# A change to a kernel

A Trainium2 kernel in raw Bass. Each change is traced through the code before it is run; then its result is given, and at the end why.

## The inputs

From the reference program:

~~~python
kernel_name = 'mk_macaron_d1_jaxref_r4_230e6f'
~~~

The reference program's inputs, by name, type and shape:

~~~text
L0_attn_X: float32 [1, 4096, 256]
L0_attn_Wq: float32 [256, 256]
L0_attn_Wk: float32 [256, 256]
L0_attn_Wv: float32 [256, 256]
L0_attn_Wo: float32 [256, 256]
L0_attn_We: float32 [32, 256]
L0_ffn_w_gate: float32 [704, 256]
L0_ffn_w_up: float32 [704, 256]
L0_ffn_w_down: float32 [256, 704]
~~~

## The kernel

This version passes the check below. Parts that the changes do not touch are left out, as marked.

~~~python
from contextlib import ExitStack, contextmanager
import numpy as np
import concourse.bass as bass
from concourse import mybir
F32 = mybir.dt.float32
F32R = mybir.dt.float32r
I32 = mybir.dt.int32
ALU = mybir.AluOpType
ACT = mybir.ActivationFunctionType
AX = mybir.AxisListType
P = 128
T = 4096
TT = T // P
D = 256
KD = D // P
H = 16
DK = D // H
DE = D // 8
I = 704
# ... lines 20 to 22 left out
BLK = 16
QB = 512
NQB = T // QB
KT = T // P
QT = QB // P
KB = T // 512
STEPS = H * NQB
# ... lines 30 to 32 left out
class Chain:
    def __init__(self, eng, sem):
        self.eng, self.sem, self.base, self.n = eng, sem, 0, 0
# ... lines 36 to 38 left out
    def settle(self):
        if not is_first(self.base) or self.n:
            self.eng.wait_ge(self.sem, self.base + self.n)
# ... lines 42 to 65 left out
def blocks_of(ap):
    return ap.rearrange("p (b i) -> p b i", i=BLK)
# ... lines 68 to 75 left out
def weights_phase(nc, sem, weights, ident, x_all, x_in, stats, out_w):
    wg, wu, wd, wq, wk, wv, wo, we = weights
    with ExitStack() as ctx:
        sb = lambda name, shape, dt=F32: ctx.enter_context(nc.sbuf_tensor(name, shape, dt))
        GT, UT = 6, 5
# ... lines 81 to 89 left out
        ps = [ctx.enter_context(nc.psum_tensor(f"w_ps{n}", [P, 1024], F32)) for n in range(2)]
# ... lines 91 to 111 left out
        def gate_up_units(m, tiles, col):
            for k in range(KD):
                turns = [(raw[m][:, t * D + k * P:t * D + (k + 1) * P], P, t * P) for t in range(tiles)]
                cols = slice(col, col + tiles * P)
# ... lines 116 to 124 left out
        def turned(u):
            part = ps[u % 2][:, 0:units[u][2]]
            return part.rearrange("p (a b) -> p a b", a=KD) if units[u][0] == 7 else part
        with nc.Block() as block:
            @block.sync
            def _(sp):
                gate_up = raw[0][:, :].rearrange("p (t d) -> p t d", d=D)
                rest = I - (GT - 1) * P
                sp.dma_start(gate_up[:, 0:GT - 1, :], wg[0:(GT - 1) * P, :].rearrange("(t p) d -> p t d", p=P)).then_inc(w_loaded[0], 16)
                sp.dma_start(gate_up[0:rest, GT - 1, :], wg[(GT - 1) * P:I, :]).then_inc(w_loaded[0], 16)
                sp.dma_start(gate_up[rest:P, GT - 1, :], wu[0:P - rest, :]).then_inc(w_loaded[0], 16)
                sp.dma_start(raw[1][:, :].rearrange("p (t d) -> p t d", d=D), wu[P - rest:I, :].rearrange("(t p) d -> p t d", p=P)).then_inc(w_loaded[1], 16)
                sp.dma_start(raw[2][:, :].rearrange("p (r i) -> p r i", r=KD)[:, :, 0:I], wd.rearrange("(r p) i -> p r i", p=P)).then_inc(w_loaded[2], 16)
# ... lines 138 to 142 left out
            def _(pool):
# ... lines 144 to 147 left out
                pool.memset(raw[2][:, :].rearrange("p (r i) -> p r i", r=KD)[:, :, I:IP], 0.0).then_inc(pad_ready, 1)
                pool.memset(around[:, 0:1], -MAGIC).then_inc(pad_ready, 1)
                pool.memset(around[:, 1:2], MAGIC).then_inc(pad_ready, 1)
                for name in ("e_hi", "e_lo"):
                    pool.memset(out_w[name][:, :, DE:P].bitcast(F32), 0.0).then_inc(pad_ready, 1)
                for m in range(2):
# ... lines 154 to 158 left out
                    pool.tensor_tensor(blocks_of(raw[m][:, :]), blocks_of(xn[m][:, :]), spread(scale[m], NB[m]), ALU.mult).then_inc(w_back, 1)
# ... lines 160 to 164 left out
                pool.tensor_tensor(blocks_of(raw[2][:, RIGHT]), blocks_of(xn[2][:, RIGHT]), spread(right_scale, IP // BLK), ALU.mult).then_inc(down_back, 1)
            @block.vector
            def _(dve):
# ... lines 168 to 201 left out
                dve.tensor_tensor(blocks_of(raw[2][:, LEFT]), blocks_of(xn[2][:, LEFT]), spread(scale_sb[2][:, 0:IP // BLK], IP // BLK), ALU.mult).then_inc(down_back, 1)
# ... lines 203 to 277 left out
def ffn_phase(nc, sem, tag, x_all, norm, ident, reload, w, out, saves, x_spill):
    stats, mean, var, tmp, rstd, root = norm
    with ExitStack() as ctx:
        sb = lambda name, shape, dt=F32: ctx.enter_context(nc.sbuf_tensor(name + tag, shape, dt))
        pb = lambda name, shape: ctx.enter_context(nc.psum_tensor(name + tag, shape, F32))
        sm = lambda name: sem(name + tag)
        J, JP = D + I, D + IP
        NX, NJ = D // BLK, (D + I) // BLK
        xc, sg = sb("xc", [P, D]), sb("sg", [P, I])
        src, xn, step, dst = [[sb(f"{name}{n}", [P, width]) for n in range(2)] for name, width in [("src", J), ("xn", J), ("step", J), ("dst", JP)]]
        scale = [sb(f"scale{n}", [P, NJ]) for n in range(2)]
        around = sb("around", [P, 2])
        xt_hi, xt_lo = sb("xt_hi", [P, KD, P], F32R), sb("xt_lo", [P, KD, P], F32R)
        ht_hi, ht_lo = [[sb(f"ht_{part}{n}", [P, KI, P], F32R) for n in range(2)] for part in ("hi", "lo")]
# ... lines 292 to 303 left out
        norm_chain, joint_chain, pool_chain, filled = sm("norm_chain"), sm("joint_chain"), sm("pool_chain"), sm("filled")
# ... lines 305 to 312 left out
        def run(eng, rounds, chains=()):
            first, last = 4, TT - 6
# ... lines 315 to 327 left out
        with nc.Block() as block:
            @block.sync
            def _(sp):
# ... lines 331 to 336 left out
                else:
                    for dst_dram, part in saves[0]:
                        sp.dma_start(dst_dram, part[:, :, :].bitcast(F32)).then_inc(saves[1], 16)
# ... lines 340 to 345 left out
            def _(pool):
# ... lines 347 to 349 left out
                for n in range(2):
                    pool.memset(dst[n][:, J:JP], 0.0).then_inc(filled, 1)
                def joint_back(t, n):
                    lo, hi = blocks_at(t)
                    cols = slice(lo * BLK, hi * BLK)
# ... lines 355 to 361 left out
                    pool.tensor_tensor(blocks_of(dst[n][:, cols]), blocks_of(xn[n][:, cols]), spread(scale[n][:, lo:hi], hi - lo), ALU.mult).then_inc(q_ready, 1)
# ... lines 363 to 369 left out
            def _(dve):
# ... lines 371 to 376 left out
                def x_lo(t):
# ... lines 378 to 380 left out
                    dve.tensor_tensor(xt_lo[:, :, :].rearrange("p a b -> p (a b)"), xt_ps[:, 0:D],
                                      xt_hi[:, :, :].rearrange("p a b -> p (a b)").bitcast(F32), ALU.subtract).then_inc(xlo_ready, 1)
# ... lines 383 to 398 left out
                def joint_max(t, n):
                    lo, hi = blocks_at(t)
# ... lines 401 to 405 left out
                def joint_scale(t, n):
                    lo, hi = blocks_at(t)
# ... lines 408 to 411 left out
                def joint_inverse(t, n):
                    lo, hi = blocks_at(t)
                    chain.settle()
                    chain.step(dve.reciprocal(inv[n][:, lo:hi], scale[n][:, lo:hi]))
                def joint_power(t, n):
                    lo, hi = blocks_at(t)
                    cols = slice(lo * BLK, hi * BLK)
# ... lines 419 to 442 left out
                def joint_back(t, n):
                    cols = slice(D, J)
# ... lines 445 to 448 left out
                    dve.tensor_tensor(blocks_of(dst[n][:, cols]), blocks_of(xn[n][:, cols]), spread(scale[n][:, NX:NJ], NJ - NX), ALU.mult).then_inc(last_q, 1)
# ... lines 450 to 482 left out
            def _(act):
# ... lines 484 to 493 left out
                def rounder(t, n):
                    lo, hi = blocks_at(t)
                    part = step[n][:, lo * BLK:hi * BLK]
                    act.wait_ge(power_ready, t + X_LEAD + 1)
                    act.activation(part, part, ACT.Relu, scale=MAGIC, bias=around[:, 0:1]).then_inc(above_ready, 1)
                    act.wait_ge(above_ready, t + X_LEAD + 1)
                    act.activation(part, part, ACT.Identity, bias=around[:, 1:2]).then_inc(step_ready, 1)
                def x_hi(t):
# ... lines 502 to 504 left out
                    act.activation(xt_hi[:, :, :].rearrange("p a b -> p (a b)"), xt_ps[:, 0:D], ACT.Copy).then_inc(xhi_ready, 1)
# ... lines 506 to 546 left out
            def _(pe):
# ... lines 548 to 554 left out
                def gate_up(t):
# ... lines 556 to 558 left out
                    for j in range(0, 2 * I, 512):
                        cols = slice(j, min(j + 512, 2 * I))
# ... lines 561 to 599 left out
                run(pe, rounds)
                def tail(last):
                    turn_h(last - 2, last % 2)
                    down(last - 3)
                    turn_h(last - 1, 1 - last % 2)
                    down(last - 2)
                    turn_h(last, last % 2)
# ... lines 607 to 613 stand in the diff
def half_rows(r, first, count):
    return slice(r * HALF + first, r * HALF + first + count)
def every_other(rows, r):
    return rows.rearrange("d (b two c) -> two d b c", two=2, c=P)[r]
def in_blocks(rows):
    return rows.bitcast(F32).rearrange("d (b c) -> d b c", c=P)
class First:
# ... lines 621 to 629 stand in the diff
        eng.dma_start(in_blocks(self.key_a[half_rows(r, 0, DE), cols]), every_other(self.scratch["c_key"][0:DE, tokens], r)).then_inc(self.keys_loaded[j], 16)
    def load_keys(self, eng, j, r):
        width = T // 2 // PIECES
        cols, tokens = slice(j * width, (j + 1) * width), slice(2 * j * width, 2 * (j + 1) * width)
        eng.dma_start(in_blocks(self.key_a[half_rows(r, DE, DK), cols]), every_other(self.scratch["k"][0:DK, 0, tokens], r)).then_inc(self.keys_loaded[j], 16)
    def load_queries(self, eng, t, r):
        cols = slice(t * QB, (t + 1) * QB)
        eng.dma_start(self.query_a[half_rows(r, 0, DE), cols].bitcast(F32), self.scratch["c_query"][0:DE, cols]).then_inc(self.queries_loaded[t], 16)
        eng.dma_start(self.query_a[half_rows(r, DE, DK), cols].bitcast(F32), self.scratch["q"][0:DK, 1, cols]).then_inc(self.queries_loaded[t], 16)
def projection_phase(nc, sem, x_all, norm, ident, w, v_all, scratch, x_spilled, first):
    stats, mean, var, tmp, rstd, root = norm
    with ExitStack() as ctx:
        sb = lambda name, shape, dt=F32: ctx.enter_context(nc.sbuf_tensor(name, shape, dt))
        xh = sb("p_xh", [P, QT, D])
        xt_hi, xt_lo = first.xt_hi, first.xt_lo
        s_hi, s_lo = [[sb(f"p_s_{part}{n}", [P, 6, QB], F32R) for n in range(2)] for part in ("hi", "lo")]
        xt_ps = ctx.enter_context(nc.psum_tensor("p_xt_ps", [P, KD, QB], F32))
        out_ps = ctx.enter_context(nc.psum_tensor("p_out_ps", [P, 6, 512], F32))
        chain, var_ready, root_ready, rstd_ready = sem("p_chain"), sem("p_var_ready"), sem("p_root_ready"), sem("p_rstd_ready")
        xh_ready, xt_ready, xhi_ready, xlo_ready = sem("p_xh_ready"), sem("p_xt_ready"), sem("p_xhi_ready"), sem("p_xlo_ready")
        out_ready, hi_ready, lo_ready, v_copied = sem("p_out_ready"), sem("p_hi_ready"), sem("p_lo_ready"), sem("p_v_copied")
        saved = [sem(f"p_saved{n}") for n in range(2)]
        PROD = [("q", 0, 0), ("q", P, 1), ("k", 0, 2), ("k", P, 3), ("e", 0, 4)]
        V_BANKS = [5, 1]
        SPLITS = [(0, SCALE, 0), (1, SCALE, 1), (2, 1.0, 2), (3, 1.0, 3), (4, 1.0, 4), (4, 0.1, 5)]
        SPLIT_BY = [1, 2, 3, 4, 6]
        NS = len(SPLITS)
        SAVES = 12
        NEXT_AFTER = 3
# ... lines 659 to 686 stand in the diff
                        for r in range(2):
                            first.load_key_positions(sp, j, r)
                            first.load_keys(sp, j, r)
                    elif b in (3, 5):
                        t = b // 2 - 1
                        wait_for_block(t)
                        for r in range(2):
                            first.load_queries(sp, t, r)
                for n in range(2):
                    sp.wait_ge(saved[n], 16 * SAVES * NQB // 2)
                sp.wait_ge(x_spilled, 16 * TT)
            @block.vector
            def _(dve):
# ... lines 700 to 702 left out
                def x_norm(b):
                    if not is_first(b):
                        dve.wait_ge(xt_ready, b)
                    for j in range(QT):
# ... lines 707 to 710 left out
                def x_lo(b, n):
                    dve.wait_ge(xhi_ready, b + 1)
                    dve.tensor_tensor(xt_lo[n], xt_ps[:, :, :], xt_hi[n].bitcast(F32), ALU.subtract).then_inc(xlo_ready, 1)
                def body(b, n):
                    if b >= 2:
                        dve.wait_ge(saved[n], 8 * SAVES * (b - n))
                    if has_next(b):
                        x_norm(b + 1)
                    for i, (bank, scale, slot) in enumerate(SPLITS):
                        if i == NEXT_AFTER and has_next(b):
                            x_lo(b + 1, (b + 1) % KEPT)
                        dve.wait_ge(hi_ready, NS * b + i + 1)
# ... lines 723 to 726 left out
                for b in range(NQB):
                    body(b, b % 2)
            @block.scalar
            def _(act):
                act.wait_ge(var_ready, 1)
                act.activation(root, var, ACT.Sqrt).then_inc(root_ready, 1)
                def x_hi(b, n):
                    act.wait_ge(xt_ready, b + 1)
                    if b >= KEPT:
                        act.wait_ge(out_ready, OUT[b - KEPT + 1])
                    act.activation(xt_hi[n], xt_ps[:, :, :], ACT.Copy).then_inc(xhi_ready, 1)
                def body(b, n):
                    if b >= 2:
                        act.wait_ge(saved[n], 8 * SAVES * (b - n))
                    for i, (bank, scale, slot) in enumerate(SPLITS):
                        if i == NEXT_AFTER and has_next(b):
                            x_hi(b + 1, (b + 1) % KEPT)
                        act.wait_ge(out_ready, OUT[b] + bank + 1)
# ... lines 745 to 750 stand in the diff
                        act.wait_ge(out_ready, OUT[b] + len(PROD) + 1 + v)
                        for i in range(2):
                            last = act.activation(v_all[:, :, b * QT + 2 * v + i, :],
                                                  out_ps[:, bank, i * D:(i + 1) * D].rearrange("p (h i) -> p h i", h=H), ACT.Copy)
                        last.then_inc(v_copied, 1)
                x_hi(0, 0)
                for b in range(NQB):
                    body(b, b % 2)
            @block.tensor
            def _(pe):
                def turn(b):
# ... lines 762 to 764 left out
                    for k in range(KD):
                        for j in range(QT):
                            last = pe.transpose(xt_ps[:, k, j * P:(j + 1) * P], xh[:, j, k * P:(k + 1) * P], ident[:, :])
                    last.then_inc(xt_ready, 1)
                def body(b, n):
                    pe.wait_ge(xlo_ready, b + 1)
                    for name, col, bank in PROD:
                        if bank == NEXT_AFTER and has_next(b):
                            turn(b + 1)
                        if not is_first(b):
                            pe.wait_ge(lo_ready, NS * (b - 1) + SPLIT_BY[bank])
                            if bank == V_BANKS[1] and b <= NQB - KEPT:
                                pe.wait_ge(v_copied, 2 * b)
                        cols = slice(col, col + P)
# ... lines 779 to 784 left out
                    for v, bank in enumerate(V_BANKS):
                        if v == 1:
                            pe.wait_ge(lo_ready, NS * b + SPLIT_BY[bank])
# ... lines 788 to 798 left out
GROUP = 4
PAIRS = KT // 2
NG = PAIRS // GROUP
UNITS = QT * KB
# ... lines 803 to 806 left out
def group_of_waves():
    waves, ended, tiles, products, count = [], [], [0, 0], [0, 0], 0
# ... lines 809 to 819 left out
        wave.sort(key=lambda item: item[1] is None or item[3] == 0)
# ... lines 821 to 828 left out
A_ROWS = DE + DK
KEY_PIECES = 4
M_ROW = 2 * DK
class Sums:
    ROWS = DK + 1
    def __init__(self, nc, ctx, sem, inverses, at):
        sb = lambda name, shape: ctx.enter_context(nc.sbuf_tensor(name, shape, F32))
# ... lines 836 to 849 left out
    def spread_inverse(self, sp, s):
        sp.wait_ge(self.inv_saved, 16 * (s + 1))
        sp.dma_start(self.wide[:, :], self.inverses[bass.ds(s, 1), :].to_broadcast([DK, QB])).then_inc(self.spread, 16)
    def store(self, sp, head, block, stored):
        first = head * DK % P
        sp.dma_start(self.at[first:first + DK, head * DK // P, block], self.wide[:, :]).then_inc(stored, 16)
    def add_halves(self, eng, s):
        upper = 32 + self.ROWS
        eng.wait_ge(self.ot_ready, s + 2)
        eng.tensor_copy(self.half[:, :], self.ot[2 * 32:2 * 32 + upper, :]).then_inc(self.moved, 1)
        eng.wait_ge(self.moved, s + 1)
        eng.tensor_tensor(self.ot[0:upper, :], self.ot[0:upper, :], self.half[:, :], ALU.add).then_inc(self.half_ready, 1)
        eng.wait_ge(self.half_ready, s + 1)
    def add_quarters(self, eng, s):
        eng.tensor_copy(self.quarter[:, :], self.ot[32:32 + self.ROWS, :]).then_inc(self.quarter_ready, 1)
        eng.wait_ge(self.quarter_ready, s + 1)
        eng.tensor_tensor(self.total[:, :], self.ot[0:self.ROWS, :], self.quarter[:, :], ALU.add).then_inc(self.total_ready, 1)
    def invert(self, eng, s):
        eng.wait_ge(self.few_loaded, 16 * (s + 1))
        eng.reciprocal(self.few[:, :], self.few[:, :]).then_inc(self.inv_ready, 1)
    def multiply(self, eng, s):
        eng.wait_ge(self.spread, 16 * (s + 1))
        eng.tensor_tensor(self.wide[:, :], self.total[0:DK, :], self.wide[:, :], ALU.mult).then_inc(self.result_ready, 1)
def attention_phase(nc, sem, ident, v_all, scratch, sums, first_keys, probs, reload, first, area, w):
    with ExitStack() as ctx:
        sb = lambda name, shape, dt=F32: ctx.enter_context(nc.sbuf_tensor(name, shape, dt))
        key_a, key_b = [[keys, sb(f"key_{name}1", [P, T // 2], F32R)] for keys, name in zip(first_keys, "ab")]
        query_a, query_c = first.query_a, sb("query_c", [P, T], F32R)
        key_c, query_b = area[:, 2 * QB:2 * QB + T // 2], [area[:, AREA - QB:AREA], area[:, 0:QB]]
        vh = [sb(f"vh{n}", [P, KT, 32]) for n in range(2)]
        tops = [sb(f"tops{n}", [P, QT, KB]) for n in range(2)]
        neg_max = [sb(f"neg_max{n}", [P, QT], F32R) for n in range(2)]
        fine = [ctx.enter_context(nc.psum_tensor(f"fine{n}", [P, 2, QB], F32)) for n in range(2)]
        coarse = [ctx.enter_context(nc.psum_tensor(f"coarse{n}", [P, 512], F32)) for n in range(COARSE)]
# ... lines 884 to 890 stand in the diff
        def channels(head):
            return slice(head * DK, (head + 1) * DK)
        def both_parts(name, head):
            return scratch[name][channels(head)].rearrange("d two t -> (d two) t")
# ... lines 895 to 908 stand in the diff
        coarse_ready, tops_ready, neg_ready = sem("coarse_ready"), sem("tops_ready"), sem("neg_ready")
        TILES = 2 * PAIRS
# ... lines 911 to 918 stand in the diff
                head, block = divmod(s, NQB)
                body(s, s % 2, head % 2, head // 2, NQB - block)
        def coarse_bank(t, idx):
            return coarse[(UNITS * t + idx) % COARSE][:, :]
        def within(s):
            return not isinstance(s, int) or s < STEPS
        with nc.Block() as block:
# ... lines 926 to 932 stand in the diff
                for n in range(2):
                    link(pool.memset(vh[n][:, :, :], 0.0))
                    link(pool.memset(vh[n][:, :, DK:DK + 1], 1.0))
                def load_v(n, head):
                    pool.tensor_copy(vh[n][:, :, 0:DK], v_all[:, head, :, :]).then_inc(v_ready, 1)
                    pool.wait_ge(v_ready, head + 1)
# ... lines 939 to 943 left out
                pool.wait_ge(late_copied, LATE)
# ... lines 945 to 948 left out
                for s in range(1, STEPS - 1):
                    combine(s)
                    head, block = divmod(s, NQB)
                    if block == 0 and head + 1 < H:
# ... lines 953 to 955 left out
            def _(sp):
                def load_keys_b(n, head, r):
                    sp.dma_start(in_blocks(key_b[n][half_rows(r, 0, M_ROW), :]), every_other(both_parts("k", head), r)).then_inc(kb_loaded[n], 16)
                def load_keys_a(n, head, r):
                    sp.dma_start(in_blocks(key_a[n][half_rows(r, DE, DK), :]), every_other(scratch["k"][channels(head), 0, :], r)).then_inc(k_loaded[n], 16)
                def load_keys(n, head, piece):
                    if piece < 2:
                        load_keys_a(n, head, piece)
                    elif piece < KEY_PIECES:
                        load_keys_b(n, head, piece - 2)
                def load_queries_b(s):
                    for r in range(2):
                        sp.dma_start(query_b[s % 2][half_rows(r, 0, M_ROW), :].bitcast(F32),
                                     both_parts("q", s // NQB)[:, tokens(s)]).then_inc(qb_loaded[s % 2], 16)
                def load_max(s, n):
                    sp.wait_ge(neg_ready, s + 1)
                    with nc.allow_non_contiguous_dma(reason="the maxima lie one to a partition"):
                        for r in range(2):
# ... lines 974 to 992 stand in the diff
                        sp.wait_ge(sums.stored, 16 * (s - 2))
                    if within(s + 1):
                        load_queries_b(s + 1)
                    if s >= 2:
                        sums.spread_inverse(sp, s - 2)
                        sp.wait_ge(sums.result_ready, s - 1)
                    if s >= 1:
                        sums.copy_sum(sp, s - 1)
                    if s >= 2:
                        sums.store(sp, (s - 2) // NQB, tokens(s - 2), sums.stored)
                    if within(s + 1):
                        load_max(s + 1, (s + 1) % 2)
                for s in range(STEPS):
# ... lines 1006 to 1013 stand in the diff
                        for dst, src, loaded in reload[block]:
                            sp.dma_start(dst, src).then_inc(loaded, 16)
                sums.save_inverse(sp, STEPS - 2)
                sp.wait_ge(sums.stored, 16 * (STEPS - 2))
                sums.spread_inverse(sp, STEPS - 2)
            @block.tensor
            def _(pe):
                def first_scores(i):
                    for n in (i, i + 1):
                        if n >= len(first_banks):
                            pe.wait_ge(tops_ready, n - len(first_banks) + 1)
                    for n in (i, i + 1):
# ... lines 1026 to 1032 stand in the diff
                        tok = slice((2 * two + i) * P, (2 * two + i + 1) * P)
                        for k in range(KD):
                            last = three_products(pe, v_banks[n % 2][:, i * D:(i + 1) * D], first.xt_hi[b % KEPT][:, k, tok], first.xt_lo[b % KEPT][:, k, tok],
                                                  w["v_hi"][:, k, :], w["v_lo"][:, k, :], k == 0, k == KD - 1)
                    last.then_inc(late_v, 1)
                def coarse_product(bank, t, keys, q, r, kb):
                    first = t % NQB * QB + q * P
                    return pe.matmul(bank, query_a[half_rows(r, 0, A_ROWS), first:first + P],
                                     key_a[keys][half_rows(r, 0, A_ROWS), kb * 512:(kb + 1) * 512], start=True, stop=True)
                def wait_for_bank(t, idx):
                    if idx == 0:
                        pe.wait_ge(qa_loaded[t % 2], QA_DMAS * (t // 2))
                    pe.wait_ge(tops_ready, UNITS * t + idx - COARSE + 1)
                def score_chunk(s, half, kp, i, r, what, at):
                    cols, queries = slice(i * P, (i + 1) * P), tokens(s)
                    if what == "low":
                        rows = half_rows(r, 0, M_ROW + 1)
                        keys, query = key_b[kp][rows, cols], query_b[half][rows, :]
                    elif what == "keys":
                        rows = half_rows(r, 0, A_ROWS)
                        keys, query = key_a[kp][rows, cols], query_a[rows, queries]
                    else:
                        rows = half_rows(r, 0, HALF)
                        keys, query = key_c[rows, cols], query_c[rows, queries]
                    return pe.matmul(fine[i % 2][:, r, :], keys, query, start=at == 0, stop=at == CHUNKS - 1)
                def times_v(s, kp, g):
                    pe.wait_ge(probs_ready, P_LEAD + TILES * s + TILES_IN_GROUP * (g + 1))
                    if g == 0:
                        pe.wait_ge(sums.ot_ready, s + 1)
                    for j in range(2 * GROUP):
                        kt, part = 2 * GROUP * g + j, j % 4
                        last = pe.matmul(o_ps[32 * part:32 * (part + 1), :], vh[kp][:, kt, :], probs[:, kt // 2 % RING, kt % 2, :],
# ... lines 1065 to 1086 stand in the diff
                    pe.wait_ge(qb_loaded[half], QB_DMAS * (s // 2 + 1))
                    pe.wait_ge(v_ready, 2 * hp + kp + 1)
                    if ends == NQB:
                        pe.wait_ge(kb_loaded[kp], KB_DMAS * (hp + 1))
# ... lines 1091 to 1098 stand in the diff
                            for r, tile, what, at, order in wave:
                                if tile is None:
                                    if within(t):
                                        idx = unit % UNITS + order
                                        wait_for_bank(t, idx)
                                        coarse_product(coarse_bank(t, idx), t, keys, idx // KB, r, unit % KB // 2 + at).then_inc(coarse_ready, 1)
                                    continue
                                if at == 0:
                                    pe.wait_ge(probs_ready, P_LEAD + TILES * s + TILES_IN_GROUP * g + TILES_ENDED.index((tile, r)) + 1 - 2 * FINE)
                                if what == "low" and g == 0 and tile == 0:
                                    pe.wait_ge(m_loaded[half], M_DMAS // 2 * (s - half) + M_DMAS)
# ... lines 1110 to 1114 left out
                        elif s > 0:
                            times_v(s - 1, (s - 1) // NQB % 2, NG - 1)
                steps(body)
                times_v(STEPS - 1, 1, NG - 1)
            @block.scalar
            def _(act):
                def take_sums(s):
# ... lines 1122 to 1153 stand in the diff
                act.sem_inc(sums.ot_ready, 1)
                def body(s, half, kp, hp, ends):
                    for g in range(NG):
                        act.wait_ge(pv_done, NG * s + g + 1)
                        for e, (tile, r) in enumerate(TILES_ENDED):
                            i = GROUP * g + tile
                            act.wait_ge(fine_ready, TILES * s + TILES_IN_GROUP * g + e + 1)
# ... lines 1161 to 1166 left out
            def _(dve):
                def reduce_max(t, n, idx, bank):
                    dve.wait_ge(coarse_ready, UNITS * t + idx + 1)
                    dve.tensor_reduce(tops[n][:, idx // KB, idx % KB:idx % KB + 1], bank, AX.X, ALU.max).then_inc(tops_ready, 1)
                def first_max(i):
                    t, q, r, kb = prologue[i]
                    dve.wait_ge(coarse_ready, i + 1)
                    dve.tensor_reduce(tops[t][:, q, 2 * kb + r:2 * kb + r + 1], first_banks[i % len(first_banks)], AX.X, ALU.max).then_inc(tops_ready, 1)
                def max_rows(t, n):
                    dve.wait_ge(tops_ready, UNITS * (t + 1))
                    if not isinstance(t, int) or t >= 2:
                        dve.wait_ge(m_loaded[n], M_DMAS // 2 * (t - n))
# ... lines 1179 to 1199 left out
def output_phase(nc, sem, x_all, norm, w, reload, x_reload, sums, more):
    stats, at = norm[0], sums.at
    with ExitStack() as ctx:
        sb = lambda name, shape, dt=F32: ctx.enter_context(nc.sbuf_tensor(name, shape, dt))
# ... lines 1204 to 1207 left out
        def tokens(b):
            return slice(b * QB, (b + 1) * QB) if isinstance(b, int) else bass.ds(b * QB, QB)
        with nc.Block() as block:
            @block.sync
            def _(sp):
                sp.wait_ge(sums.result_ready, LAST)
                sums.store(sp, H - 1, tokens(NQB - 2), sums.late_stored)
                for dst, src, loaded in more:
                    sp.dma_start(dst, src).then_inc(loaded, 16)
# ... lines 1217 to 1223 left out
            def _(act):
                def high(b, n):
                    if isinstance(b, int) and b == 0:
                        act.wait_ge(sums.stored, 16 * (LAST - 1))
                    if isinstance(b, int) and b >= NQB - 2:
                        act.wait_ge(sums.late_stored, 16 * (b + 3 - NQB))
                    if not isinstance(b, int) or b >= 2:
                        act.wait_ge(y_ready, b - 1)
                    act.activation(at_hi[n][:, :, :], at[:, :, tokens(b)], ACT.Copy).then_inc(ahi_ready, 1)
                in_pairs(act, NQB, high)
            @block.gpsimd
            def _(pool):
                def low(b, n):
# ... lines 1237 to 1239 left out
                    pool.tensor_tensor(at_lo[n][:, :, :], at[:, :, tokens(b)], at_hi[n][:, :, :].bitcast(F32), ALU.subtract).then_inc(alo_ready, 1)
# ... lines 1241 to 1256 left out
            def _(dve):
                def statistics(b):
                    dve.wait_ge(x_done, b + 1)
                    for j in range(QT):
                        dve.bn_stats(stats[:, b * QT + j, :], x_all[:, b * QT + j, :]).then_inc(stats_done, 1)
# ... lines 1262 to 1277 left out
def macaron_kernel(nc, x, wq, wk, wv, wo, we, w_gate, w_up, w_down, out):
    with ExitStack() as ctx:
        sem = lambda name: ctx.enter_context(nc.semaphore(name))
        def sbufs(stack, shapes):
            return {name: stack.enter_context(nc.sbuf_tensor(name, shape, dt)) for name, (shape, dt) in shapes.items()}
        FFN_W = {"gu_hi": ([P, KD, 2 * I], F32R), "gu_lo": ([P, KD, 2 * I], F32R), "d_hi": ([P, KI, D], F32R), "d_lo": ([P, KI, D], F32R)}
        OUT_W = {"o_hi": ([P, KD, D], F32R), "o_lo": ([P, KD, D], F32R)}
        ATTN_W = {f"{n}_{part}": ([P, KD, P if n == "e" else D], F32R) for n in "vqke" for part in ("hi", "lo")}
        dram = {name: nc.dram_tensor("saved_" + name, shape, F32, kind="Internal").ap() for name, (shape, dt) in {**FFN_W, **OUT_W}.items()}
        scratch = {name: nc.dram_tensor("scratch_" + name, [rows, T], F32, kind="Internal").ap()
                   for name, rows in [("c_key", 2 * DE), ("c_query", 2 * DE)]} | {n: nc.dram_tensor("scratch_" + n, [D, 2, T], F32, kind="Internal").ap() for n in "qk"} | {"inv_sums": nc.dram_tensor("scratch_inv_sums", [STEPS, QB], F32, kind="Internal").ap()}
        keep = sbufs(ctx, {"x_all": ([P, TT, D], F32), "ident": ([P, P], F32), "stats": ([P, TT, 6], F32),
# ... lines 1290 to 1295 left out
        v_all = ctx.enter_context(nc.sbuf_tensor("v_all", [P, H, TT, DK], F32))
        area = ctx.enter_context(nc.sbuf_tensor("area", [P, AREA], F32R))
        w, used = {}, 0
        for n, (shape, dt) in ATTN_W.items():
            size = shape[1] * shape[2]
            w[n] = area[:, used:used + size].rearrange("p (a b) -> p a b", a=shape[1])
            used += size
        with ExitStack() as ffn_w:
            wf, wo_split = sbufs(ffn_w, FFN_W), sbufs(ffn_w, OUT_W)
# ... lines 1305 to 1316 stand in the diff
            for n, (shape, dt), loaded in (("d_" + part, FFN_W["d_" + part], ffn_reload), ("o_" + part, OUT_W["o_" + part], o_reload)):
                again[n] = keys[:, cols:cols + shape[1] * shape[2]].rearrange("p (a b) -> p a b", a=shape[1])
                early.append((again[n].bitcast(F32), dram[n], loaded))
                cols += shape[1] * shape[2]
        probs = x_all[:, :, :].rearrange("p t d -> p (t d)").rearrange("p (i r q) -> p i r q", r=2, q=QB)
        x_again = v_all[:, :, :, :].rearrange("p h t d -> p (h t d)").rearrange("p (t d) -> p t d", d=D)
        X_PARTS = 4
        back = [(x_again[:, c * TT // X_PARTS:(c + 1) * TT // X_PARTS, :], spilled[:, c * TT // X_PARTS:(c + 1) * TT // X_PARTS, :], x_reload) for c in range(X_PARTS)]
        reload = [[part] for part in early[0:2]] + [[part] for part in back[0:2]] + [[early[2], back[2]], [early[3], back[3]]]
        attention_phase(nc, sem, ident, v_all, scratch, sums, first_keys, probs, reload, first, area, w)
        again.update({n: home[:, 0:KD * 2 * I].rearrange("p (a b) -> p a b", a=KD) for n, home in (("gu_hi", early_sb["query_a"]), ("gu_lo", area))})
# ... lines 1328 to 1342 left out
~~~

## The check

Each version is built for the chip and then run in the instruction-level simulator with its race detector on. The run must end, and the outputs must be finite and agree with the reference within bounds. A version can fail by a data race, a semaphore race, a deadlock, NaN or inf, wrong values, a read of memory that it has not written, or a refusal by the build. The simulator fills memory that was never written with NaN and refuses most reads of bytes that still belong to an earlier tile.

## Change 1, to the kernel above

~~~diff
--- before.py
+++ after.py
@@ -607,7 +607,7 @@
                     down(last - 1)
                     down(last)
                 tail(TT - 1)
-KEPT = 4
+KEPT, IN_AT = 5, 4
 AREA = 3584
 PIECES = 4
 HALF = P // 2
@@ -621,9 +621,13 @@
     KEY_DMAS, QUERY_DMAS = 16 * 4, 16 * 4
     def __init__(self, sem, key_a, query_a, turned_x, scratch):
         self.key_a, self.query_a, self.scratch = key_a, query_a, scratch
-        parts = turned_x[:, :].rearrange("p (b part k t) -> p b part k t", b=KEPT, part=2, k=KD)
-        self.xt_hi, self.xt_lo = [[parts[:, n, part, :, :] for n in range(KEPT)] for part in range(2)]
+        blocks = [parts for tensor in turned_x for parts in self.blocks_of(tensor)]
+        self.xt_hi, self.xt_lo = [[parts[:, part, :, :] for parts in blocks] for part in range(2)]
         self.keys_loaded, self.queries_loaded = [sem(f"first_keys{j}") for j in range(PIECES)], [sem(f"first_queries{t}") for t in range(2)]
+    def blocks_of(self, tensor):
+        size = 2 * KD * QB
+        parts = tensor[:, :].rearrange("p (b part k t) -> p b part k t", part=2, k=KD, t=QB)
+        return [parts[:, n] for n in range(tensor.shape[1] // size)]
     def load_key_positions(self, eng, j, r):
         width = T // 2 // PIECES
         cols, tokens = slice(j * width, (j + 1) * width), slice(2 * j * width, 2 * (j + 1) * width)
@@ -659,28 +663,31 @@
         OUT = [0]
         for b in range(NQB):
             OUT.append(OUT[-1] + len(PROD) + (len(V_BANKS) if b < NQB - KEPT else 0))
+        def store(eng, b, slot, part):
+            n, cols = b % 2, slice(b * QB, (b + 1) * QB)
+            rows = (s_hi if part == "hi" else s_lo)[n][:, slot, :].bitcast(F32)
+            if slot < 4:
+                place = int((part == "lo") == (slot >= 2))
+                dst = scratch["qk"[slot // 2]][slot % 2 * P:(slot % 2 + 1) * P, place, cols]
+            else:
+                place = int(part == "lo")
+                dst, rows = scratch["c_key" if slot == 4 else "c_query"][place * DE:(place + 1) * DE, cols], rows[0:DE, :]
+            eng.dma_start(dst, rows).then_inc(saved[n], 16)
         with nc.Block() as block:
             @block.sync
             def _(sp):
                 def body(b, n):
-                    cols = slice(b * QB, (b + 1) * QB)
                     for slot in range(NS):
                         sp.wait_ge(hi_ready, NS * b + slot + 1)
                         sp.wait_ge(lo_ready, NS * b + slot + 1)
-                        hi, lo = s_hi[n][:, slot, :].bitcast(F32), s_lo[n][:, slot, :].bitcast(F32)
-                        if slot < 4:
-                            dst, channels = scratch["qk"[slot // 2]], slice(slot % 2 * P, (slot % 2 + 1) * P)
-                            for part, rows in enumerate((lo, hi) if slot < 2 else (hi, lo)):
-                                sp.dma_start(dst[channels, part, cols], rows).then_inc(saved[n], 16)
-                        else:
-                            dst = scratch["c_key"] if slot == 4 else scratch["c_query"]
-                            for i, part in enumerate((hi, lo)):
-                                sp.dma_start(dst[i * DE:(i + 1) * DE, cols], part[0:DE, :]).then_inc(saved[n], 16)
+                        if b < NQB - 1:
+                            store(sp, b, slot, "hi")
+                        store(sp, b, slot, "lo")
                 def wait_for_block(b):
                     sp.wait_ge(saved[b % 2], 16 * SAVES * (b // 2 + 1))
                 for b in range(NQB):
                     body(b, b % 2)
-                    if b >= 2 and b % 2 == 0:
+                    if b in (2, 4):
                         j = b // 2 - 1
                         wait_for_block(2 * j)
                         wait_for_block(2 * j + 1)
@@ -745,6 +752,9 @@
                         if slot == 5:
                             act.wait_ge(lo_ready, NS * b + 5)
                         act.activation(s_hi[n][:, slot, :], out_ps[:, bank, :], ACT.Copy, scale=scale).then_inc(hi_ready, 1)
+                        if b == NQB - 1:
+                            act.wait_ge(hi_ready, NS * b + i + 1)
+                            store(act, b, slot, "hi")
                     if b >= NQB - KEPT:
                         return
                     for v, bank in enumerate(V_BANKS):
@@ -884,7 +894,9 @@
         o_ps = ctx.enter_context(nc.psum_tensor("o_ps", [P, QB], F32))
         first_banks = [bank[:, :] for bank in coarse] + [fine[0][:, r, :] for r in range(2)]
         v_banks = [fine[1][:, n, :] for n in range(2)]
-        prologue = [(0, q, r, kb) for q in range(QT) for kb in range(PIECES - 1) for r in range(2)] + [(0, q, r, PIECES - 1) for q in range(QT) for r in range(2)]
+        prologue = [(0, q, r, kb) for q in range(QT) for kb in range(PIECES - 2) for r in range(2)]
+        FIRST_USE = [len(prologue), len(prologue) + QT * 2]
+        prologue += [(0, q, r, kb) for kb in range(PIECES - 2, PIECES) for q in range(QT) for r in range(2)]
         prologue += [(1, idx // KB, idx % 2, idx % KB // 2) for idx in range(AHEAD)]
         def tokens(s):
             return slice(s % NQB * QB, (s % NQB + 1) * QB)
@@ -895,14 +907,19 @@
         def load_heads_queries(eng, s, loaded):
             for r in range(2):
                 eng.dma_start(query_a[half_rows(r, DE, DK), tokens(s)].bitcast(F32), scratch["q"][channels(s // NQB), 1, tokens(s)]).then_inc(loaded[s % 2], 16)
-        def load_query_positions(eng, cols, loaded):
+        def load_positions(eng, buffer, start, row, count, r, loaded):
+            eng.dma_start(in_blocks(buffer[half_rows(r, start, count), :]), every_other(scratch["c_key"][row:row + count, :], r)).then_inc(loaded, 16)
+        def load_query_c(eng, cols, r, loaded):
+            eng.dma_start(query_c[half_rows(r, 0, HALF), cols].bitcast(F32), scratch["c_query"][:, cols]).then_inc(loaded, 16)
+        def load_positions_of_block(eng, t):
             for r in range(2):
-                eng.dma_start(query_a[half_rows(r, 0, DE), cols].bitcast(F32), scratch["c_query"][0:DE, cols]).then_inc(loaded, 16)
+                eng.dma_start(query_a[half_rows(r, 0, DE), tokens(t)].bitcast(F32), scratch["c_query"][0:DE, tokens(t)]).then_inc(qc_loaded[t % 2], 16)
+                load_query_c(eng, tokens(t), r, qc_loaded[t % 2])
         filled, v_filled = sem("filled"), sem("v_filled")
         c_loaded = [sem(f"c_loaded{n}") for n in range(2)]
         k_loaded, kb_loaded = [[sem(f"{name}_loaded{n}") for n in range(2)] for name in ("k", "kb")]
         qa_loaded, qb_loaded, m_loaded = [[sem(f"{name}_loaded{n}") for n in range(2)] for name in ("qa", "qb", "m")]
-        qc_loaded = [sem(f"qc_loaded{n}") for n in range(2)]
+        qc_loaded, first_qc = [sem(f"qc_loaded{n}") for n in range(2)], sem("first_qc")
         late_v, late_copied = sem("late_v"), sem("late_copied")
         v_ready, table_loaded = sem("v_ready"), sem("table_loaded")
         fine_ready, probs_ready, pv_done = sem("fine_ready"), sem("probs_ready"), sem("pv_done")
@@ -911,8 +928,9 @@
         FINE = len(fine)
         P_LEAD, V_LEAD = UNITS + AHEAD, RING // GROUP
         C_DMAS, K_DMAS, KB_DMAS, QA_DMAS, QB_DMAS, M_DMAS = [16 * 4, 16 * 2], 16 * 2, 16 * 2, 16 * 2, 16 * 2, 16 * 2 * QT
-        QC_DMAS = [16 * 2, 16 * 4]
+        FIRST_QC, QC_DMAS = 16 * 2, 16 * 4
         LATE = KEPT * QT // 2
+        LATE_BLOCKS = sorted(range(NQB - KEPT, NQB), key=lambda b: b % KEPT < IN_AT)
         V_AFTER = [2 * i + 1 for i in range(LATE)]
         def steps(body):
             for s in range(STEPS):
@@ -926,7 +944,9 @@
             @block.gpsimd
             def _(pool):
                 link = Chain(pool, filled)
-                for n in range(2):
+                for n in (1, 0):
+                    if n == 0:
+                        pool.wait_ge(late_v, QT // 2)
                     for r in range(2):
                         link(pool.memset(key_b[n][half_rows(r, M_ROW, 1), :].bitcast(F32), 1.0))
                 link = Chain(pool, v_filled)
@@ -974,19 +994,23 @@
                             for j in range(QT):
                                 sp.dma_start(query_b[n][half_rows(r, M_ROW, 1), j * P:(j + 1) * P].bitcast(F32),
                                              neg_max[n][:, j:j + 1].bitcast(F32)).then_inc(m_loaded[n], 16)
-                for r in range(2):
-                    first.load_keys(sp, PIECES - 1, r)
+                for j in range(PIECES - 2, PIECES):
+                    for r in range(2):
+                        first.load_keys(sp, j, r)
                 load_queries_b(0)
+                sp.wait_ge(late_v, QT // 2)
                 for piece in range(2, KEY_PIECES):
                     load_keys(0, 0, piece)
                 load_max(0, 0)
+                sp.wait_ge(m_loaded[0], M_DMAS)
                 load_heads_queries(sp, 2, qa_loaded)
-                for piece in range(KEY_PIECES):
-                    load_keys(1, 1, piece)
+                load_positions_of_block(sp, 2)
                 def step(s):
                     sp.wait_ge(probs_ready, P_LEAD + TILES * s)
                     if within(s + 3):
                         load_heads_queries(sp, s + 3, qa_loaded)
+                    if s + 3 < NQB:
+                        load_positions_of_block(sp, s + 3)
                     if s >= 2:
                         sums.save_inverse(sp, s - 2)
                     if s > 2:
@@ -1006,8 +1030,10 @@
                     step(s)
                     head, block = divmod(s - 2, NQB)
                     after, piece = divmod(s - 1, NQB)
-                    if 0 < after < H - 1:
+                    if 0 <= after < H - 1:
                         load_keys((after + 1) % 2, after + 1, piece)
+                    if s in (2, 3):
+                        load_positions(sp, key_a[1], 0, 0, DE, s - 2, c_loaded[1])
                     if head == H - 1:
                         if block == 0:
                             sp.wait_ge(v_ready, H)
@@ -1026,7 +1052,7 @@
                         t, q, r, kb = prologue[n]
                         coarse_product(first_banks[n % len(first_banks)], t, 0, q, r, kb).then_inc(coarse_ready, 1)
                 def first_v(n):
-                    b, two = NQB - KEPT + n // (QT // 2), n % (QT // 2)
+                    b, two = LATE_BLOCKS[n // (QT // 2)], n % (QT // 2)
                     if n >= len(v_banks):
                         pe.wait_ge(late_copied, n - len(v_banks) + 1)
                     for i in range(2):
@@ -1065,22 +1091,21 @@
                                          start=g == 0 and j < 4, stop=g == NG - 1 and j >= 2 * GROUP - 4)
                     last.then_inc(pv_done, 1)
                 pe.sem_inc(pv_done, V_LEAD)
-                for j in range(PIECES - 1):
+                for j in range(PIECES - 2):
                     pe.wait_ge(first.keys_loaded[j], first.KEY_DMAS)
                 for t in range(2):
                     pe.wait_ge(first.queries_loaded[t], first.QUERY_DMAS)
                 done = 0
                 for i in range(0, UNITS + AHEAD, 2):
-                    if prologue[i][3] == PIECES - 1 and i < UNITS - KB + 2:
-                        pe.wait_ge(first.keys_loaded[PIECES - 1], first.KEY_DMAS)
+                    if i in FIRST_USE:
+                        pe.wait_ge(first.keys_loaded[prologue[i][3]], first.KEY_DMAS)
                     first_scores(i)
                     if i // 2 in V_AFTER:
                         first_v(done)
                         done += 1
                 pe.wait_ge(late_copied, LATE)
-                for n in range(2):
-                    pe.wait_ge(c_loaded[n], C_DMAS[n])
-                pe.wait_ge(qc_loaded[0], QC_DMAS[0])
+                pe.wait_ge(c_loaded[0], C_DMAS[0])
+                pe.wait_ge(first_qc, FIRST_QC)
                 pe.wait_ge(filled, 4)
                 pe.wait_ge(tops_ready, UNITS + AHEAD)
                 def body(s, half, kp, hp, ends):
@@ -1091,8 +1116,10 @@
                     for g in range(NG):
                         unit = AHEAD + UNITS_IN_GROUP * g
                         t, keys = (s + 1, 1 - kp if ends == 1 else kp) if unit < UNITS else (s + 2, 1 - kp if ends <= 2 else kp)
-                        if s == 0 and unit == UNITS:
-                            pe.wait_ge(qc_loaded[1], QC_DMAS[1])
+                        if unit == UNITS and s + 2 < NQB:
+                            pe.wait_ge(qc_loaded[s % 2], QC_DMAS * (s // 2 + 1))
+                        if unit == UNITS and s == NQB - 2:
+                            pe.wait_ge(c_loaded[1], C_DMAS[1])
                         if unit == UNITS and ends == 2 and within(t):
                             pe.wait_ge(k_loaded[1 - kp], K_DMAS * (hp + 1))
                         for wave in GROUP_WAVES:
@@ -1122,32 +1149,23 @@
                     act.wait_ge(pv_done, V_LEAD + NG * (s + 1))
                     act.wait_ge(sums.total_ready, s + 1)
                     act.activation(sums.ot[:, :], o_ps[0:3 * 32 + sums.ROWS, :], ACT.Copy).then_inc(sums.ot_ready, 1)
-                def load_positions(buffer, first, row, count, loaded):
-                    for r in range(2):
-                        act.dma_start(in_blocks(buffer[half_rows(r, first, count), :]), every_other(scratch["c_key"][row:row + count, :], r)).then_inc(loaded, 16)
-                def load_query_c(cols, loaded):
-                    for r in range(2):
-                        act.dma_start(query_c[half_rows(r, 0, HALF), cols].bitcast(F32), scratch["c_query"][:, cols]).then_inc(loaded, 16)
                 def late_copy(n):
                     act.wait_ge(late_v, n + 1)
                     for i in range(2):
-                        last = act.activation(v_all[:, :, (NQB - KEPT) * QT + 2 * n + i, :],
+                        last = act.activation(v_all[:, :, LATE_BLOCKS[n // (QT // 2)] * QT + 2 * (n % (QT // 2)) + i, :],
                                               v_banks[n % 2][:, i * D:(i + 1) * D].rearrange("p (h i) -> p h i", h=H), ACT.Copy)
                     last.then_inc(late_copied, 1)
-                soon, rest = slice(0, 2 * QB), slice(2 * QB, T)
-                for r in range(2):
-                    first.load_key_positions(act, PIECES - 1, r)
-                late_copy(0)
-                load_positions(key_c, 0, DE, DE, c_loaded[0])
-                late_copy(1)
-                load_positions(key_c, DE, 0, DE, c_loaded[0])
-                late_copy(2)
-                load_query_c(soon, qc_loaded[0])
-                for n in range(3, LATE):
+                for j in range(PIECES - 2, PIECES):
+                    for r in range(2):
+                        first.load_key_positions(act, j, r)
+                for n in range(LATE):
                     late_copy(n)
-                load_positions(key_a[1], 0, 0, DE, c_loaded[1])
-                load_query_positions(act, rest, qc_loaded[1])
-                load_query_c(rest, qc_loaded[1])
+                    if n < 2:
+                        for r in range(2):
+                            load_positions(act, key_c, n * DE, (1 - n) * DE, DE, r, c_loaded[0])
+                    elif n == 2:
+                        for r in range(2):
+                            load_query_c(act, slice(0, 2 * QB), r, first_qc)
                 act.activation(sums.few[0:1, 0:1], ident[0:1, 0:1], ACT.Exp).then_inc(table_loaded, 1)
                 act.wait_ge(table_loaded, 1)
                 act.sem_inc(probs_ready, P_LEAD)
@@ -1305,12 +1323,12 @@
             weights_phase(nc, sem, (w_gate, w_up, w_down, wq, wk, wv, wo, we), ident, x_all, x, keep["stats"],
                           {**w, **wf, **wo_split})
             ffn_phase(nc, sem, "_1", x_all, norm, ident, None, wf, None, ([(dram[n], {**wf, **wo_split}[n]) for n in dram], w_saved), (spilled, x_spilled))
-        early_sb = sbufs(ctx, {"key_a0": ([P, T // 2], F32R), "query_a": ([P, T], F32R), "turned_x": ([P, KEPT * 2 * KD * QB], F32R)})
-        first = First(sem, early_sb["key_a0"], early_sb["query_a"], early_sb["turned_x"], scratch)
+        early_sb = sbufs(ctx, {"key_a0": ([P, T // 2], F32R), "query_a": ([P, T], F32R), "turned_x": ([P, IN_AT * 2 * KD * QB], F32R), "key_b0": ([P, T // 2], F32R)})
+        first = First(sem, early_sb["key_a0"], early_sb["query_a"], (early_sb["turned_x"], early_sb["key_b0"]), scratch)
         projection_phase(nc, sem, x_all, norm, ident, w, v_all, scratch, x_spilled, first)
         at = early_sb["turned_x"][:, :].bitcast(F32).rearrange("p (k t) -> p k t", k=KD)
         sums = Sums(nc, ctx, sem, scratch["inv_sums"], at)
-        first_keys = [early_sb["key_a0"], ctx.enter_context(nc.sbuf_tensor("key_b0", [P, T // 2], F32R))]
+        first_keys = [early_sb["key_a0"], early_sb["key_b0"]]
         again, early = {}, []
         for keys, part in zip(first_keys, ("hi", "lo")):
             cols = 0
~~~

### Trace

1. The hunks in order.
- `KEPT, IN_AT = 5, 4`: kept turned blocks, LATE and OUT change.
- `First`: block views over two tensors, `turned_x` and `key_b0`.
- Projection: `store` helper; block 7's "hi" stores move to ACT; keys 0 and 1 only are loaded (`b in (2, 4)`).
- Prologue order and `FIRST_USE`.
- `load_positions`, `load_query_c`, `load_positions_of_block`; semaphore `first_qc`; constants.
- `LATE_BLOCKS`; Pool memsets `key_b[1]` first, then `key_b[0]` behind `late_v`.
- SP prologue and steps: waits on `late_v` and `m_loaded[0]`, per-block positions, head 1's keys and `key_a[1]` positions inside the steps.
- PE waits on `keys_loaded`, `qc_loaded`, `c_loaded[1]`; ACT's loads around `late_copy`.
- Allocation of `key_b0` before projection.

2. Block views. One block is `2 * KD * QB` = 2048 columns. `turned_x` has 4 * 2048 = 8192, so n = 0..3; `key_b0` has T // 2 = 2048, so n = 0. `blocks` has 5 entries, and `parts[:, part, :, :]` is [P, 2, 512]. The later view `at` needs KD * T = 8192 columns, which `IN_AT * 2 * KD * QB` still gives. The name `blocks_of` is reached through `self`, so the module function is not shadowed.

3. Space in projection, bytes per partition: x_all 32768, ident 512, stats 768, v_all 32768, area 14336, key_a0 8192, query_a 16384, turned_x 32768, key_b0 8192, p_xh 4096, the four s tensors 49152. The sum is 199936, about 195 KiB, beside the roughly 208 KiB usable by the Trainium skill's SBUF page. The small norm tensors in lines left out would need over 12 KiB to matter. Attention holds the same set as before, since `key_b0` only moved earlier.

4. Slot reuse in projection. NQB - KEPT = 3, so V is made for blocks 0..2 and blocks 3..7 are kept in slots 3, 4, 0, 1, 2. Is slot 0 rewritten for block 5 while PE reads block 0? `act.wait_ge(out_ready, OUT[b - KEPT + 1])` waits OUT[1] = 7, all of block 0 with its two V products. Block 7 waits OUT[3] = 21. `x_lo` follows `xhi_ready`. For PSUM bank 1, `b <= NQB - KEPT` covers b = 3 with `v_copied` 6, which is the total made.

5. Store destinations. q (slot < 2): lo gives True == False, place 0; hi gives place 1, as `(lo, hi)` did. k: lo gives 1, hi 0. c_key and c_query: hi 0, lo 1. All match the removed lines. Each block still makes 12 stores.

6. Does ACT's store read s_hi too early, or spoil `saved[1]`? `act.wait_ge(hi_ready, NS * b + i + 1)` precedes it, and `hi_ready` rises on ACT alone. DVE in block 7 waits `8 * SAVES * (b - n)` = 576, and ACT's stores of block 7 may land before that wait is reached. ACT itself passed 576 before writing any hi of block 7, so those increments lie wholly above 576 and cannot stand in for blocks 1, 3, 5. SP's `wait_for_block(3)` wants 384 at b = 4, when blocks 1 and 3 only have been issued. SP ends at 16 * 12 * 4 = 768 on both, covering ACT's stores before the tensors are freed.

7. Keys. Pieces 0 and 1 load at b = 2 and 4; `wait_for_block` covers blocks 0..1 and 2..3. Pieces 2 and 3 load in attention: SP issues `load_keys`, ACT `load_key_positions`, each 2 DMAs, 64 in all = `KEY_DMAS`. The first prologue part has 4 * 2 * 2 = 16 entries, so `FIRST_USE` = [16, 24]; `prologue[16][3]` = 2 and `prologue[24][3]` = 3, and both indices are even, so the loop hits them. Each (q, r, kb) occurs once, 32 in all.

8. Late V. LATE = 10, `V_AFTER` = 1, 3, ..., 19. The loop reaches 19 only when UNITS + AHEAD >= 40, so AHEAD >= 8. AHEAD's line is left out. The printed test `unit == UNITS` on `AHEAD + UNITS_IN_GROUP * g`, with 32 units over four groups, is met for g < 4 only with AHEAD at 8, 16 or 24, and the old code needed it for its `qc_loaded[1]` wait. At 8 the last trip is i = 38, i // 2 = 19: just enough.

9. `LATE_BLOCKS`: only b = 4 has b % 5 = 4, so the order is [4, 3, 5, 6, 7]. n = 0, 1 read block 4, in `key_b0`. PE's `first_v` and `late_copy` use the same index for the same token tiles; together with blocks 0..2 all of `v_all` is written.

10. Is `key_b0` overwritten too soon? SP's `sp.wait_ge(late_v, QT // 2)` is 2, after both matmul groups of block 4; the increment sits on the last matmul, and matmuls complete in program order. Pool has the same wait before its memset of row 32 of each half, disjoint from SP's rows 0..31. `filled` still reaches 4. Could these waits cycle? PE runs first_v(0) and (1) at i = 2 and 6, needing pieces 0 and 1 and queries loaded in projection, so nothing there depends on SP or Pool.

11. SP's new `m_loaded[0]` wait: `load_max` issues 2 * 4 DMAs = 128 = `M_DMAS`, none later on that semaphore before it. `neg_ready` needs PE's prologue, whose pieces 2 and 3 SP issued earlier. It terminates.

12. Positions. One block is 4 DMAs = 64 = `QC_DMAS`. Block 2 comes first on `qc_loaded[0]`; step s issues block s + 3 up to 7. PE at s = 0 wants 64 on [0], s = 1 64 on [1], s = 2 128 (blocks 2, 4), s = 5 192 (3, 5, 7). Can block 4 fill block 2's count? SP's step(1) waits `P_LEAD + TILES`, hence all of step 0's probabilities, the last of which follow PE's wait inside s = 0. Blocks 0 and 1 of `query_c` come under `first_qc`, 32 = 2 DMAs.

13. `key_c` occupies area columns 1024:3072, the q and k weights; late V reads columns 0:1024, and `query_b[0]` takes 3072:3584. `query_b[1]`, on columns 0:512, is loaded in step(0) behind `probs_ready`, which ACT raises only after every late copy. The two position loads keep row pairs (0, DE) and (DE, 0), 4 DMAs = 64.

14. Head 1's keys. `after` = 0 for s = 1..8, pieces 0..3 at s = 1..4 into index 1; s = 0 gives after = -1 and is excluded. `key_a[1]` positions load at s = 2, 3, 32 = `C_DMAS[1]`. First use is t = 8 at s = 6, unit 32, after both the `c_loaded[1]` and `k_loaded[1]` waits; `kb_loaded[1]` is awaited at s = 8. Nothing has read those buffers before.

15. Weighing. Counts, views and orders close. The riskiest access is the reuse of `key_b0` as a fifth turned block; `sp.wait_ge(late_v, QT // 2)` and Pool's equal wait, with block 4 first in `LATE_BLOCKS`, close it. What remains uncertain is left-out AHEAD, the total of semaphores (one more), and how strictly the detector views ACT's increments of `saved[1]` beside DVE's wait. The forecast is a pass.

Verdict before the run: it passes the check (chance of passing: 83 in 100).

### Result

The version passed the check. It also gave the right result on a Trainium2 chip.

## Why change 1 passed

A near version failed with a data race:

~~~text
RaceCondition: Single-core race (core 0)
READ(key_b0) without proper synchronization with prior op WRITE(key_b0) which is Pool instruction #131, but this READ is only synchronized with Pool instructions through #130.
Prior Instruction I-2895 :  PL Memset out=[dt.float32@key_b0_set+65536:[[2048, 1], [1, 2048]]] mode=Const constant=1065353216  update:S[filled]++1
Current Instruction I-7259 :  PE Matmult out=[dt.float32@fine1_set:[[1024, 128], [1, 256]]] in=[dt.float32r@area_set:[[3584, 128], [1, 256]], dt.float32r@key_b0_set:[[2048, 128], [1, 128]]] start_tensor_calc=True stop_tensor_calc=False tile_size=(128, 128) tile_position=(0, 0) 
~~~

From that version to this one:

~~~diff
--- before.py
+++ after.py
@@ -945,5 +945,7 @@
             def _(pool):
                 link = Chain(pool, filled)
-                for n in range(2):
+                for n in (1, 0):
+                    if n == 0:
+                        pool.wait_ge(late_v, QT // 2)
                     for r in range(2):
                         link(pool.memset(key_b[n][half_rows(r, M_ROW, 1), :].bitcast(F32), 1.0))
~~~

The riskiest spot is `key_b0`, which now holds the turned x of block 4 and only afterwards becomes head 0's key buffer. Five engines touch it. ACT and DVE fill it in projection, PE reads it in `first_v`, and SP and Pool then write keys and the constant row.

`LATE_BLOCKS` puts block 4 first, so `first_v(0)` and `first_v(1)` are its only readers in attention. Each raises `late_v` on its last matmul. SP's loads wait on `sp.wait_ge(late_v, QT // 2)`, which is 2, and Pool has the same wait before the `n == 0` memsets.

The near version lacks Pool's wait. Its message names that pair. A Memset of 1.0 (constant 1065353216) lands at `key_b0_set+65536`; 65536 / 2048 is partition 32, which is `M_ROW` of half 0. The Matmult reads all 128 partitions of `key_b0` from column 0, against `area` into `fine1`, as `first_v(0)` does. The read is synchronized only through Pool #130, and the memset is #131. The likely harm is ones in the turned x, hence wrong V for block 4 (not run).

The order `(1, 0)` lets `key_b[1]` be filled without waiting. The deciding rule is in the code and the message: a buffer's new writer must be ordered after its old reader.

The trace in hindsight. The forecast was right. Step 10 decided it: it paired SP's wait and Pool's equal wait with the reads of block 4, and the near version shows what the Pool wait prevents.

One false count, in step 8: `unit == UNITS` "is met for g < 4 only with AHEAD at 8, 16 or 24". With its own spacing of 8, AHEAD = 32 also meets it, at g = 0. The conclusion that AHEAD is at least 8 stands. That step rested on left-out lines for AHEAD and UNITS_IN_GROUP.

The pass settles the three doubts of step 15 for the simulator: AHEAD, the semaphore total, and ACT's increments of `saved[1]` beside DVE's wait.

To carry over. When a change lends a later buffer to an earlier phase, list every engine that writes it in its later role, small constant fills included, and check that each one is ordered after the last borrowed read.
